# A change to a kernel

A Trainium2 kernel in raw Bass. Each change is traced through the code before it is run; then its result is given, and at the end why.

## The inputs

The reference program's inputs, by name, type and shape:

~~~text
x: float32 [128, 32, 256]
ctx_512: float32 [128, 257, 64]
L0_xattn_Wq: float32 [2048, 256]
L0_xattn_w_kc_q: float32 [16, 128, 192]
L0_xattn_w_kc_kv: float32 [16, 128, 64]
L0_xattn_W_qr: float32 [16, 192, 64]
L0_xattn_W_kr: float32 [16, 64, 64]
L0_xattn_Wo: float32 [256, 2048]
L0_attn_Wq: float32 [256, 1024]
L0_attn_Wk: float32 [256, 1024]
L0_attn_Wv: float32 [256, 2048]
L0_attn_Wg: float32 [256, 2048]
L0_attn_Ws: float32 [256, 1024]
L0_attn_Wo: float32 [2048, 256]
L0_attn_g_norm_weight: float32 [128]
L0_ffn_down_w: float32 [256, 128]
L0_ffn_down_b: float32 [128]
L0_ffn_up_w: float32 [128, 256]
L0_ffn_up_b: float32 [256]
L0_ffn_router_w: float32 [256, 8]
L0_ffn_router_b: float32 [8]
L0_ffn_shared_w1: float32 [128, 128]
L0_ffn_shared_b1: float32 [128]
L0_ffn_shared_w2: float32 [128, 128]
L0_ffn_shared_b2: float32 [128]
L0_ffn_core_w: float32 [256, 256]
L0_ffn_core_b: float32 [256]
L0_ffn_e0_w1: float32 [128, 128]
L0_ffn_e0_b1: float32 [128]
L0_ffn_e0_w2: float32 [128, 128]
L0_ffn_e0_b2: float32 [128]
L0_ffn_e1_w1: float32 [128, 256]
L0_ffn_e1_b1: float32 [256]
L0_ffn_e1_w2: float32 [256, 128]
L0_ffn_e1_b2: float32 [128]
L0_ffn_e2_w1: float32 [128, 384]
L0_ffn_e2_b1: float32 [384]
L0_ffn_e2_w2: float32 [384, 128]
L0_ffn_e2_b2: float32 [128]
L0_ffn_e3_w1: float32 [128, 512]
L0_ffn_e3_b1: float32 [512]
L0_ffn_e3_w2: float32 [512, 128]
L0_ffn_e3_b2: float32 [128]
L0_ffn_e4_w1: float32 [128, 128]
L0_ffn_e4_b1: float32 [128]
L0_ffn_e4_w2: float32 [128, 128]
L0_ffn_e4_b2: float32 [128]
L0_ffn_e5_w1: float32 [128, 256]
L0_ffn_e5_b1: float32 [256]
L0_ffn_e5_w2: float32 [256, 128]
L0_ffn_e5_b2: float32 [128]
L0_ffn_e6_w1: float32 [128, 384]
L0_ffn_e6_b1: float32 [384]
L0_ffn_e6_w2: float32 [384, 128]
L0_ffn_e6_b2: float32 [128]
L0_ffn_e7_w1: float32 [128, 512]
L0_ffn_e7_b1: float32 [512]
L0_ffn_e7_w2: float32 [512, 128]
L0_ffn_e7_b2: float32 [128]
~~~

## The kernel

This version passes the check below. Parts that the changes do not touch are left out, as marked.

~~~python
from contextlib import ExitStack
import numpy as np
import concourse.bass as bass
from concourse import mybir
F32 = mybir.dt.float32
F32R = mybir.dt.float32r
ALU = mybir.AluOpType
ACT = mybir.ActivationFunctionType
X = mybir.AxisListType.X
P = 128
B, S, D = 128, 32, 256
ROWS = B * S
NT = ROWS // P
BT = P // S
DC = D // P
EPS = 1e-5
L, H, HK, CD, CQ, R = 257, 16, 128, 64, 192, 64
# ... lines 18 to 22 left out
AH, DK, DV, M = 16, 64, 128, 64
GH = 4
NG = AH // GH
HID = [128, 256, 384, 512, 128, 256, 384, 512]
NE = len(HID)
# ... lines 28 to 32 left out
def until(eng, sem, count):
    if not (isinstance(count, int) and count <= 0):
        eng.wait_ge(sem, count)
# ... lines 36 to 43 left out
        def at(o):
            u = t + o
            if isinstance(u, int) and not 0 <= u < units:
                return None
            return u, (b + o) % group, i + (b + o) // group
# ... lines 49 to 60 left out
def row_statistics(sem, block, ctx, nc, stats, mean, rstd, half, tag, x_sb=None, x_loaded=()):
# ... lines 62 to 66 left out
    def _(dve):
        if x_sb is not None:
# ... lines 69 to 73 left out
            dve.wait_ge(stats_done, NT)
        dve.tensor_tensor(mean[:, :], stats[:, :, 1], stats[:, :, 4], ALU.add).then_inc(step_done, 1)
        dve.tensor_tensor(diff[:, :], stats[:, :, 1], stats[:, :, 4], ALU.subtract).then_inc(step_done, 1)
        dve.tensor_tensor(var[:, :], stats[:, :, 2], stats[:, :, 5], ALU.add).then_inc(step_done, 1)
        dve.wait_ge(step_done, 3)
        dve.tensor_scalar(mean[:, :], mean[:, :], 0.5, None, ALU.mult).then_inc(step_done, 1)
        dve.scalar_tensor_tensor(diff[:, :], diff[:, :], 0.25, diff[:, :], ALU.mult, ALU.mult).then_inc(step_done, 1)
        dve.tensor_scalar(var[:, :], var[:, :], 1.0 / D, EPS, ALU.mult, ALU.add).then_inc(step_done, 1)
        dve.wait_ge(step_done, 6)
        dve.tensor_tensor(var[:, :], var[:, :], diff[:, :], ALU.add).then_inc(var_done, 1)
    @block.gpsimd
    def _(pool):
        pool.wait_ge(var_done, 1)
        pool.tensor_tensor(rstd[:, :], var[:, :], half[:, 0:NT], ALU.pow).then_inc(rstd_done, 1)
def transposed_rows(nc, sem, x_sb, mean, rstd, ident, place, tag):
    RING = 4
    with ExitStack() as ctx:
# ... lines 91 to 95 left out
        def _(dve):
            def step(at):
                i, b, _ = at(0)
                until(dve, turn_done, i - RING + 1)
                dve.tensor_scalar(xn[:, b, :], x_sb[:, i, :], mean[:, bass.ds(i, 1)], rstd[:, bass.ds(i, 1)],
                                  ALU.subtract, ALU.mult).then_inc(xn_ready, 1)
# ... lines 102 to 113 left out
        def _(act):
            def step(at):
                i, b, _ = at(0)
                until(act, turn_done, i + 1)
                act.activation(place(i), turned[:, b, 0:D].rearrange("p (c b s) -> p c b s", c=DC, b=BT),
                               ACT.Copy).then_inc(place_done, 1)
            steps(act, step, NT, RING, 0, 0)
def fold_weights(nc, sem, w, hh, qmap, gmap, omap, tag, beside=None):
    with ExitStack() as ctx:
        def sb(name, shape):
            return ctx.enter_context(nc.sbuf_tensor(f"{tag}_{name}", shape, F32))
        def banks(name):
            return [ctx.enter_context(nc.psum_tensor(f"{tag}_{name}{k}", [P, 512], F32)) for k in range(2)]
# ... lines 127 to 129 left out
        loaded = [sem(f"{tag}_{n}_loaded") for n in ("q", "g", "o")]
# ... lines 131 to 137 left out
        def _(sp):
            sp.dma_start(wq[:, :, :], w["wq"][h0 * HK:(h0 + HH) * HK, :].rearrange("(h k) d -> k h d", k=HK)).then_inc(loaded[0], 16)
            sp.dma_start(wkq[:, :, :], w["wkq"][h0:h0 + HH].rearrange("h k q -> k h q")).then_inc(loaded[0], 16)
            sp.dma_start(wqr[:, :, :], w["wqr_t"][h0:h0 + HH].rearrange("h r q -> r h q")).then_inc(loaded[1], 16)
            sp.dma_start(wkr[:, :, :], w["wkr_t"][h0:h0 + HH].rearrange("h r d -> r h d")).then_inc(loaded[1], 16)
            sp.dma_start(wkv[:, :, :], w["wkv"][h0:h0 + HH].rearrange("h k d -> k h d")).then_inc(loaded[2], 16)
            sp.dma_start(wo[:, :, :], w["xwo_t"][h0 * HK:(h0 + HH) * HK, :].rearrange("(h k) d -> k h d", k=HK)).then_inc(loaded[2], 16)
        @block.tensor
        def _(pe):
            pe.wait_ge(loaded[0], 32)
            for h in range(HH):
# ... lines 149 to 154 left out
                if h == 0:
                    pe.wait_ge(loaded[1], 32)
                    pe.wait_ge(loaded[2], 32)
# ... lines 158 to 164 left out
                pe.matmul(o_ps[n][e:e + CD, 0:D], wkv[:, h, :], wo[:, h, :], start=True, stop=True).then_inc(product_done, 1)
        @block.scalar
        def _(act):
            for h in range(HH):
                n, e = h % 2, h % 2 * CD
                act.wait_ge(product_done, 3 * h + 1)
                act.activation(qmap[0][:, :, h, :], q_ps[n][0:QC, :].rearrange("p (c d) -> p c d", c=2), ACT.Copy).then_inc(q_copied, 1)
                act.wait_ge(product_done, 3 * h + 2)
                act.activation(gmap[:, :, h, :], g_ps[n][0:QC, 0:2 * CD].rearrange("p (c d) -> p c d", c=2), ACT.Copy).then_inc(g_copied, 1)
                act.wait_ge(product_done, 3 * h + 3)
                act.activation(omap[e:e + CD, h // 2, :], o_ps[n][e:e + CD, 0:D], ACT.Copy).then_inc(o_copied, 1)
# ... lines 176 to 181 left out
def make_queries(nc, sem, qmap, gmap, cos_q, sin_q, xnt, queries, tag):
    units = S // SG * NP
    with ExitStack() as ctx:
        def sb(name, shape):
            return ctx.enter_context(nc.sbuf_tensor(f"{tag}_{name}", shape, F32))
# ... lines 187 to 201 left out
        def _(act):
            def step(at):
                if at(2):
                    u, n, g = at(2)
                    for k in range(2):
# ... lines 207 to 209 left out
                        act.activation(half(turned_high, n, k), half(turned, n, k), ACT.Copy).then_inc(high_ready, 1)
                if at(1):
# ... lines 212 to 214 left out
                    act.activation(maps[n % 2][:, :, :, 0, :], map_ps[0][:, :, :, :], ACT.Copy).then_inc(map_copied[0], 1)
# ... lines 216 to 260 left out
        def _(pe):
            def step(at):
                if at(1):
# ... lines 264 to 266 left out
                    for e in range(2):
                        until(pe, map_copied[e], u)
                        for m in range(DC):
# ... lines 270 to 273 left out
                if at(0):
# ... lines 275 to 278 left out
                    for s in range(SG):
                        s_at = g * SG + s
                        for m in range(DC):
                            last = pe.matmul(query_ps[n % 2][:, s, :], maps[n % 2][:, m, s, :, :],
                                             xnt[:, m, bass.ds(s_at, 1), :], start=m == 0, stop=m == DC - 1)
                    last.then_inc(query_done, 1)
            steps(pe, step, units, NP, 1, 0)
def attend(nc, sem, w, x_sb, queries, omap, cos_k, sin_k, ident, tag, stats=None, ahead=()):
    with ExitStack() as ctx:
        def sb(name, shape):
            return ctx.enter_context(nc.sbuf_tensor(f"{tag}_{name}", shape, F32))
        def ps(name, shape):
            return ctx.enter_context(nc.psum_tensor(f"{tag}_{name}", shape, F32))
# ... lines 292 to 295 left out
        keys_high, keys_low, query_high, query_low = (
            [ctx.enter_context(nc.sbuf_tensor(f"{tag}_{name}{n}", shape, F32R)) for n in range(2)]
# ... lines 298 to 300 left out
        total = sb("total", [P, 2, 2])
# ... lines 302 to 312 left out
        names = ("cleared", "rows_cleared", "product", "swapped", "keys_ready",
                 "query0_high_ready", "query0_low_ready", "query1_high_ready", "query1_low_ready", "keys_low_ready", "keys_turned", "keys_t_ready", "scored", "peak_ready",
                 "padded", "weighed", "weights_turned", "weights_t0", "weights_t1", "summed", "inverted", "context_ready",
                 "context_turned", "context_t_ready", "projected", "added", "stats_done", "ahead_loaded")
# ... lines 317 to 321 left out
        def _(sp):
            sp.wait_ge(s["cleared"], 1)
            def step(at):
                if at(4):
                    u, n, g = at(4)
                    until(sp, s["product"], u - 3)
                    until(sp, s["swapped"], u - 3)
                    full = (LC - 1) * LN
# ... lines 330 to 336 stand in the diff
                last = pool.memset(raw[n][:, LC - 1, :], 0.0)
            last.then_inc(s["cleared"], 1)
            for t in keys:
                pool.memset(t[:, :, :, :], 0.0)
            for t in query_high + query_low:
# ... lines 342 to 344 left out
            def step(at):
# ... lines 346 to 351 left out
                if at(3):
# ... lines 353 to 356 left out
                    pool.tensor_tensor(direct[:, :, :], raw[n][:, :, :], cos_k[:, :, :], ALU.mult).then_inc(s["product"], 1)
                    pool.tensor_tensor(swap[:, :, 0:h], raw[n][:, :, h:CD], sin_k[:, :, 0:h], ALU.mult)
                    pool.tensor_tensor(swap[:, :, h:CD], raw[n][:, :, 0:h], sin_k[:, :, h:CD], ALU.mult).then_inc(s["swapped"], 1)
# ... lines 360 to 362 left out
                    for e in range(2):
                        last = pool.tensor_tensor(keys[n][0:LN, :, e, :], direct[:, :, :], swap[:, :, :], ALU.add)
# ... lines 365 to 367 left out
        def _(pe):
            def step(at):
# ... lines 370 to 382 left out
                if at(-2):
                    u, n, g = at(-2)
                    pe.wait_ge(s["context_ready"], u + 1)
                    pe.wait_ge(s["keys_low_ready"], min(u + 4, B) if isinstance(u, int) else u + 4)
# ... lines 387 to 406 left out
                if at(-2) and at(-2)[1] == BT - 1:
                    u, n, g = at(-2)
                    pe.wait_ge(s["context_t_ready"], u + 1)
                    pe.wait_ge(s["weighed"], min(u + 3, B) if isinstance(u, int) else u + 3)
                    for c in range(DC):
# ... lines 412 to 422 left out
                            last = pe.matmul(sum_ps[:, e * CD:(e + 1) * CD], weights_t[n % 2][:, e, c, :], keys[n][:, c, 0, :],
                                             start=c == 0, stop=c == LC - 1)
                    last.then_inc(s["summed"], 1)
            pe.wait_ge(s["padded"], 1)
            pe.wait_ge(s["rows_cleared"], 1)
# ... lines 428 to 435 stand in the diff
                if at(2):
                    u, n, g = at(2)
                    act.activation(of_pairs(query_high[n % 2][0:CD, 0, :]), queries[0:CD, :, :, bass.ds(u, 1)].rearrange("p a s o -> p a (s o)"),
                                   ACT.Copy).then_inc(s["query0_high_ready"], 1)
                if at(-2):
# ... lines 441 to 444 left out
                    act.activation(context_t[:, :, n, :], turn_ps[:, 0:P].rearrange("p (a s) -> p a s", a=NP), ACT.Copy).then_inc(s["context_t_ready"], 1)
                if at(2):
# ... lines 447 to 450 left out
                    act.activation(keys_high[n % 2][:, :], turn_ps[:, 0:LC * LN], ACT.Copy).then_inc(s["keys_t_ready"], 1)
                if at(0):
# ... lines 453 to 455 left out
                    act.activation(weights_t[n % 2][0:LN, 0, :, :], weight_ps[0:LN, 0, 0:LC * P].rearrange("p (c q) -> p c q", c=LC), ACT.Copy).then_inc(s["weights_t0"], 1)
                if at(1):
                    u, n, g = at(1)
                    act.wait_ge(s["peak_ready"], u + 1)
                    until(act, s["weights_turned"], u - 1)
                    until(act, s["inverted"], u - 1)
                    for e in range(2):
                        last = act.activation(weights[n % 2][:, e, 0:L], score_ps[n % 2][:, e, 0:L], ACT.Exp, bias=peak[:, n % 2, e:e + 1],
# ... lines 464 to 470 stand in the diff
                dve.memset(weights_t[n][:, :, :, :], 0.0)
                last = dve.memset(weights[n][:, :, L:LC * LN], 0.0)
            last.then_inc(s["padded"], 1)
            dve.wait_ge(s["padded"], 1)
            dve.wait_ge(s["rows_cleared"], 1)
            def step(at):
                if at(-1):
                    u, n, g = at(-1)
                    dve.wait_ge(s["weighed"], u + 1)
                    dve.reciprocal(inverse[:, n % 2, :], total[:, n % 2, :]).then_inc(s["inverted"], 1)
                if at(2):
                    u, n, g = at(2)
                    until(dve, s["scored"], u - 1)
                    mine = queries[CD:P, :, :, bass.ds(u, 1)].rearrange("p a s o -> p a (s o)")
                    dve.tensor_scalar(of_pairs(query_high[n % 2][CD:P, 1, :]), mine, 1.0, None, ALU.mult).then_inc(s["query1_high_ready"], 1)
                    dve.wait_ge(s["query1_high_ready"], u + 1)
                    dve.tensor_tensor(of_pairs(query_low[n % 2][CD:P, 1, :]), mine, of_pairs(query_high[n % 2][CD:P, 1, :].bitcast(F32)),
                                      ALU.subtract).then_inc(s["query1_low_ready"], 1)
                if at(1):
# ... lines 490 to 492 left out
                    dve.tensor_reduce(peak[:, n % 2, :], score_ps[n % 2][:, :, 0:L], X, ALU.max, negate=True).then_inc(s["peak_ready"], 1)
# ... lines 494 to 503 left out
                if at(-2) and at(-2)[1] == BT - 1:
                    u, n, g = at(-2)
                    dve.wait_ge(s["projected"], g + 1)
                    rows = x_sb[:, g, :].rearrange("p (c d) -> p c d", c=DC)
                    dve.tensor_tensor(rows, project_ps, rows, ALU.add).then_inc(s["added"], 1)
                    if stats is not None:
                        dve.wait_ge(s["added"], g + 1)
                if at(-1):
# ... lines 512 to 515 left out
                    dve.tensor_tensor(context[n % 2][:, :, :], sum_ps[:, 0:2 * CD].rearrange("p (e d) -> p e d", e=2),
                                      inverse[:, n % 2, :].unsqueeze(2).to_broadcast([P, 2, CD]), ALU.mult).then_inc(s["context_ready"], 1)
                if stats is not None and at(-2) and at(-2)[1] == BT - 1:
# ... lines 519 to 521 left out
def split_weights(sem, block, ctx, nc, w, raw, wo_split, norm_w, others, tag):
    wo = ctx.enter_context(nc.sbuf_tensor(f"{tag}_wo", [DV, AH, D], F32))
# ... lines 524 to 528 left out
    def _(sp):
        sp.dma_start(wo[:, :, :], w["awo"].rearrange("(h v) n -> v h n", v=DV)).then_inc(wo_loaded, 16)
        sp.dma_start(scaled[:, :], norm_w.rearrange("(v o) -> v o", o=1)).then_inc(wo_loaded, 16)
        for to, source in others:
            sp.dma_start(to[:, :, :], source.rearrange("(c p) n -> p c n", p=P)).then_inc(others_loaded, 16)
        sp.wait_ge(others_loaded, 16 * len(others))
    @block.gpsimd
    def _(pool):
        pool.wait_ge(wo_loaded, 32)
        pool.tensor_scalar(wo[:, :, :], wo[:, :, :], scaled[:, 0:1], 0.5, ALU.mult, ALU.mult).then_inc(wo_scaled, 1)
    @block.scalar
    def _(act):
        for k, (full, (high, low)) in enumerate(parts):
            if k == len(raw):
                act.wait_ge(wo_scaled, 1)
            act.activation(high[:, :, :], full[:, :, :], ACT.Copy).then_inc(high_ready, 1)
# ... lines 545 to 549 left out
def slot_attention(nc, sem, w, x_sb, mean, rstd, ident, mask, weights, wide, stats, tag="s"):
    units = NT * NG
    with ExitStack() as ctx:
        def sb(name, shape):
            return ctx.enter_context(nc.sbuf_tensor(f"{tag}_{name}", shape, F32))
        def ring(name, n, shape):
            return [sb(f"{name}{k}", shape) for k in range(n)]
        def ps(name, shape):
            return ctx.enter_context(nc.psum_tensor(f"{tag}_{name}", shape, F32))
        GK, GM, GV = GH * DK, GH * M, GH * DV
        wq, wk, ws, wv, wg, wo = weights
# ... lines 561 to 565 left out
        values, gate = carve(4), carve(4)
        qk = [t.rearrange("p (a j r) -> p a j r", a=2, j=2) for t in carve(2)]
        tanh, squares, heads = carve(3)
        first, second = (t.rearrange("p (e j r) -> p e j r", e=2, j=2) for t in carve(2))
        rows = sb("rows", [P, D])
        rows_t = sb("rows_t", [P, DC, P])
        rows_high, rows_low = (ctx.enter_context(nc.sbuf_tensor(f"{tag}_rows_{n}", [P, DC, P], F32R)) for n in ("high", "low"))
# ... lines 573 to 579 left out
        prob = sb("prob", [P, GM])
        total = ring("total", 2, [P, GH])
# ... lines 582 to 586 left out
        s_ps, qk_ps, vg_ps, out_ps = ps("s_ps", [P, 512]), ps("qk_ps", [P, 512]), ps("vg_ps", [P, 512]), ps("out_ps", [P, 512])
# ... lines 588 to 590 left out
        names = ("stats_done", "slots_high_ready", "slots_low_ready", "mask_exact_ready", "rows_high_ready", "rows_low_ready", "heads_high_ready", "heads_low_ready", "mask_ready", "power_ready",
                 "rows_ready", "rows_turned", "rows_t_ready", "s_done", "clipped_ready", "slots_ready",
                 "qk_done", "qk_ready", "v_done", "v_ready", "g_done", "tanh_ready", "gate_ready",
# ... lines 594 to 599 left out
        def upto(n):
            return min(n, units) if isinstance(n, int) else n
        def by_head(ap, width):
            return ap.rearrange("p (h k) -> p h k", k=width)
        def over(ap, width):
            return ap.unsqueeze(2).to_broadcast([P, GH, width])
        @block.gpsimd
        def _(pool):
            pool.memset(minus_half[:, :], -0.5).then_inc(s["power_ready"], 1)
            pool.wait_ge(s["power_ready"], 1)
            def step(at):
                if at(-1):
# ... lines 612 to 614 left out
                    pool.tensor_tensor(prob_z[:, :], prob[:, :], inv_z[n % 2][:, :], ALU.mult).then_inc(s["prob_z_ready"], 1)
# ... lines 616 to 621 left out
                    u, n, g = at(1)
                    pool.wait_ge(s["slots_high_ready"], u + 1)
                    until(pool, s["z_done"], u)
                    pool.tensor_tensor(slots_low[:, :], slots[n % 2][:, :], slots_high[:, :].bitcast(F32), ALU.subtract).then_inc(s["slots_low_ready"], 1)
                if at(2) and at(2)[1] == 0:
# ... lines 627 to 632 stand in the diff
        def _(pe):
            pe.wait_ge(s["mask_exact_ready"], 1)
            def step(at):
                if at(1):
                    u, n, g = at(1)
                    pe.wait_ge(s["rows_t_ready"], g + 1)
                    pe.wait_ge(s["rows_high_ready"], g + 1)
                    until(pe, s["inv_z_ready"], u - 1)
                    until(pe, s["clipped_ready"], u)
                    for c in range(DC):
                        last = pe.matmul(s_ps[:, 0:GM], rows_t[:, c, :], ws[:, c, n * GM:(n + 1) * GM], start=c == 0, stop=c == DC - 1)
                    last.then_inc(s["s_done"], 1)
                    until(pe, s["qk_ready"], u)
                    until(pe, s["heads_high_ready"], u - 3)
                    until(pe, s["heads_low_ready"], u - 3)
                    for a, weight in enumerate((wq, wk)):
                        for j in range(2):
                            for c in range(DC):
                                last = pe.matmul(qk_ps[:, (2 * a + j) * P:(2 * a + j + 1) * P],
                                                 weight[:, c, n * GK + j * P:n * GK + (j + 1) * P], rows_t[:, c, :],
                                                 start=c == 0, stop=c == DC - 1)
# ... lines 654 to 663 left out
                if at(0):
# ... lines 665 to 670 left out
                    pe.matmul(s_ps[:, 256:256 + GM], mask_exact[:, :], slots_low[:, :], start=True, stop=False)
                    pe.matmul(s_ps[:, 256:256 + GM], mask_exact[:, :], slots_high[:, :], start=False, stop=True).then_inc(s["z_done"], 1)
# ... lines 673 to 685 left out
                if at(1):
                    u, n, g = at(1)
                    until(pe, s["gate_ready"], u)
                    pe.wait_ge(s["rows_low_ready"], g + 1)
                    for c in range(DC):
                        last = split_product(pe, vg_ps[:, :], (rows_high[:, c, :], rows_low[:, c, :]),
                                             [half[:, c, n * GV:(n + 1) * GV] for half in wv], c == 0, c == DC - 1)
# ... lines 693 to 726 left out
                if at(2) and at(2)[1] == 0:
# ... lines 728 to 732 left out
                    last.then_inc(s["rows_turned"], 1)
# ... lines 734 to 755 left out
        def _(act):
            def step(at):
                if at(-1):
# ... lines 759 to 762 left out
                    act.activation(prob[:, :], ok[:, :], ACT.Exp).then_inc(s["prob_ready"], 1)
                if at(1):
# ... lines 765 to 767 left out
                    act.activation(qk[n % 2][:, :, :, :], qk_ps[:, :].rearrange("p (a j r) -> p a j r", a=2, j=2), ACT.Copy).then_inc(s["qk_ready"], 1)
# ... lines 769 to 777 left out
                if at(0):
# ... lines 779 to 781 left out
                    act.activation(slots_t[n % 2][:, :, :], slot_ps[:, 0:GM].rearrange("p (j r) -> p j r", j=2), ACT.Copy).then_inc(s["slots_t_ready"], 1)
                if at(1):
# ... lines 784 to 787 left out
                    act.activation(slots_high[:, :], slots[n % 2][:, :], ACT.Copy).then_inc(s["slots_high_ready"], 1)
                if at(1):
# ... lines 790 to 792 left out
                    act.activation(values[n][:, :], vg_ps[:, :], ACT.Copy).then_inc(s["v_ready"], 1)
                if at(-1):
# ... lines 795 to 797 left out
                    act.activation(prob_t[:, :, :], slot_ps[:, 0:GM].rearrange("p (j r) -> p j r", j=2), ACT.Copy).then_inc(s["prob_t_ready"], 1)
                if at(1):
                    u, n, g = at(1)
                    act.wait_ge(s["g_done"], u + 1)
                    until(act, s["gate_ready"], u)
                    act.activation(tanh[:, :], vg_ps[:, :], ACT.Tanh, scale=0.5).then_inc(s["tanh_ready"], 1)
# ... lines 804 to 810 stand in the diff
                    act.wait_ge(s["heads_turned"], u + 1)
                    until(act, s["projected"], u)
                    until(act, s["heads_low_ready"], u)
                    act.activation(heads_high[:, :, :], qk_ps[:, :].rearrange("p (h r) -> p h r", h=GH), ACT.Copy).then_inc(s["heads_high_ready"], 1)
            steps(act, step, units, NG, 2, 2)
        @block.vector
        def _(dve):
            dve.tensor_scalar(mask_exact[:, :], mask[:, :], 1.0, None, ALU.mult).then_inc(s["mask_exact_ready"], 1)
            dve.tensor_scalar(mask_q[:, :], mask[:, :], float(DK) ** -0.5, None, ALU.mult).then_inc(s["mask_ready"], 1)
            dve.wait_ge(s["mask_ready"], 1)
            def step(at):
                if at(-4) and at(-4)[1] == NG - 1:
                    dve.wait_ge(s["added"], at(-4)[2] + 1)
                if at(-1):
# ... lines 825 to 828 left out
                    dve.tensor_tensor(ok[:, :], slot_ps[:, 256:256 + GM], inv_z[n % 2][:, :], ALU.mult).then_inc(s["ok_ready"], 1)
                    dve.wait_ge(s["ok_ready"], u + 1)
                    dve.tensor_reduce(peak[:, :], by_head(ok[:, :], M), X, ALU.max).then_inc(s["peak_ready"], 1)
# ... lines 832 to 836 left out
                if at(1):
# ... lines 838 to 840 left out
                    dve.tensor_scalar(slots[n % 2][:, :], s_ps[:, 0:GM], -32.0, 32.0, ALU.max, ALU.min).then_inc(s["clipped_ready"], 1)
                if at(-1):
                    u, n, g = at(-1)
                    dve.wait_ge(s["prob_ready"], u + 1)
                    dve.tensor_reduce(total[n % 2][:, :], by_head(prob[:, :], M), X, ALU.add).then_inc(s["total_ready"], 1)
                if at(-2):
                    u, n, g = at(-2)
                    dve.wait_ge(s["total_ready"], u + 1)
                    dve.scalar_tensor_tensor(eps_sum[:, :], total[n % 2][:, :], EPS, total[n % 2][:, :], ALU.mult, ALU.mult).then_inc(s["eps_ready"], 1)
# ... lines 850 to 852 left out
                    dve.scalar_tensor_tensor(mean_sq[:, :], square_sum[:, :], 1.0 / DV, eps_sum[:, :], ALU.mult, ALU.add).then_inc(s["mean_sq_ready"], 1)
                if at(0):
# ... lines 855 to 857 left out
                    dve.tensor_tensor(first[:, :, :, :], pair_ps[:, :, 0:2 * P].rearrange("p e (j r) -> p e j r", j=2),
                                      mask_q[:, :].unsqueeze(1).unsqueeze(1).to_broadcast([P, 2, 2, P]), ALU.mult).then_inc(s["first_ready"], 1)
                    dve.wait_ge(s["z_done"], u + 1)
                    until(dve, s["prob_z_ready"], u - 1)
                    dve.reciprocal(inv_z[n % 2][:, :], s_ps[:, 256:256 + GM]).then_inc(s["inv_z_ready"], 1)
                if at(-2):
                    u, n, g = at(-2)
                    dve.wait_ge(s["root_ready"], u + 1)
                    dve.wait_ge(s["gate_ready"], u + 1)
                    until(dve, s["heads_turned"], u)
                    for h in range(GH):
# ... lines 869 to 883 stand in the diff
                    until(dve, s["head_done"], u)
                    dve.tensor_tensor(second[:, :, :, :], pair_ps[:, :, 0:2 * P].rearrange("p e (j r) -> p e j r", j=2),
                                      mask[:, :].unsqueeze(1).unsqueeze(1).to_broadcast([P, 2, 2, P]), ALU.mult).then_inc(s["second_ready"], 1)
                if at(-3) and at(-3)[1] == NG - 1:
                    u, n, g = at(-3)
                    dve.wait_ge(s["projected"], u + 1)
                    dve.tensor_tensor(x_sb[:, g, :], out_ps[:, 0:D], x_sb[:, g, :], ALU.add).then_inc(s["added"], 1)
                if at(3) and at(3)[1] == 0:
                    u, n, g = at(3)
                    until(dve, s["rows_turned"], g)
                    dve.tensor_scalar(rows[:, :], x_sb[:, g, :], mean[:, bass.ds(g, 1)], rstd[:, bass.ds(g, 1)],
                                      ALU.subtract, ALU.mult).then_inc(s["rows_ready"], 1)
            steps(dve, step, units, NG, 3, 4)
def route(nc, sem, w, rows_t, coef, mix, w2, b1, ident, experts_loaded, w1, w1_split, tag="r"):
    groups = NT // TG
    with ExitStack() as ctx:
        def sb(name, shape):
            return ctx.enter_context(nc.sbuf_tensor(f"{tag}_{name}", shape, F32))
# ... lines 902 to 913 stand in the diff
        b2_to = sb("b2_to", [NE + 1, NE + 2])
        gelu_b1 = sb("gelu_b1", [P, NCH])
        spread = sb("spread", [P, NCH, NE + 2])
        flat_ps = [ps(f"flat_ps{n}", [P, 512]) for n in range(2)]
        logit_ps = [ps(f"logit_ps{n}", [P, 512]) for n in range(2)]
        mix_ps = ps("mix_ps", [P, 512])
        names = ("loaded", "w1_high_ready", "w1_low_ready", "flat_done", "flat_ready", "logit_done", "logit_ready",
                 "w2_scaled", "chain", "shifted", "exp_done", "gap_ready", "ratio_done", "cleared", "gelu_done",
# ... lines 922 to 934 stand in the diff
        def _(pool):
            pool.memset(spread[:, :, :], 0.0).then_inc(s["cleared"], 1)
            pool.wait_ge(s["w1_high_ready"], 1)
            pool.tensor_tensor(w1_split[1][:, :, :], w1[:, :, :], w1_split[0][:, :, :].bitcast(F32), ALU.subtract).then_inc(s["w1_low_ready"], 1)
        @block.tensor
        def _(pe):
            pe.wait_ge(s["loaded"], 16 * 6)
            def step(at):
                if at(0):
                    u, n, g = at(0)
                    until(pe, s["flat_ready"], u - 1)
                    for c in range(DC):
                        last = pe.matmul(flat_ps[n][0:NE, :], router_w[:, c, :], rows_t[:, c, bass.ds(u * TG * P, TG * P)],
                                         start=c == 0, stop=c == DC - 1)
                    last.then_inc(s["flat_done"], 1)
                if at(-1):
# ... lines 951 to 953 left out
                    for k in range(TG):
                        last = pe.transpose(logit_ps[n][:, k * NE:(k + 1) * NE], flat[n][:, k, :], ident[0:NE, 0:NE])
# ... lines 956 to 958 left out
            pe.matmul(mix_ps[0:NE + 2, 0:FL], b2_to[:, :], b2[:, :], start=True, stop=False)
            for c in range(NCH):
                last = pe.matmul(mix_ps[0:NE + 2, 0:FL], spread[:, c, :], w2[:, c + 1, :], start=False, stop=c == NCH - 1)
            last.then_inc(s["mix_done"], 1)
        @block.scalar
        def _(act):
            act.wait_ge(experts_loaded, 48)
            act.activation(gelu_b1[:, :], b1[:, 1:NCH + 1], ACT.Gelu).then_inc(s["gelu_done"], 1)
            def step(at):
# ... lines 968 to 970 left out
                act.activation(flat[n][:, :, :], flat_ps[n][0:NE, :].rearrange("e (k r) -> e k r", k=TG), ACT.Copy).then_inc(s["flat_ready"], 1)
            steps(act, step, groups, 2, 0, 0, loop=False)
            act.activation(w1_split[0][:, :, :], w1[:, :, :], ACT.Copy).then_inc(s["w1_high_ready"], 1)
            act.wait_ge(s["shifted"], 1)
            act.activation(prob[:, :, :], logits[:, :, :], ACT.Exp).then_inc(s["exp_done"], 1)
# ... lines 976 to 978 left out
            act.activation(mix[:, :], mix_ps[0:NE + 2, 0:FL], ACT.Copy).then_inc(s["mix_ready"], 1)
        @block.vector
        def _(dve):
            link = [0]
            def then(ins):
                link[0] += 1
                ins.then_inc(s["chain"], 1)
                dve.wait_ge(s["chain"], link[0])
            dve.wait_ge(s["loaded"], 16 * 6)
            dve.wait_ge(experts_loaded, 48)
            dve.tensor_scalar(w2[:, 0, :], w2[:, 0, :], 0.1, None, ALU.mult).then_inc(s["w2_scaled"], 1)
            then(dve.scalar_tensor_tensor(router_b[:, :], cost[:, :], -COST_LAMBDA, router_b[:, :], ALU.mult, ALU.add))
            dve.wait_ge(s["gelu_done"], 1)
            dve.wait_ge(s["cleared"], 1)
            for c in range(NCH):
                e = CHUNK_EXPERT[c]
                dve.tensor_scalar(spread[:, c, e:e + 1], gelu_b1[:, c:c + 1], -1.0, None, ALU.mult)
            dve.tensor_copy(spread[:, :, NE], gelu_b1[:, :]).then_inc(s["spread_ready"], 1)
            def step(at):
                u, n, g = at(0)
                dve.wait_ge(s["logit_done"], u + 1)
                dve.tensor_tensor(logits[:, bass.ds(u * TG, TG), :], logit_ps[n][:, 0:TG * NE].rearrange("p (k e) -> p k e", e=NE),
                                  router_b[:, :].unsqueeze(1).to_broadcast([P, TG, NE]), ALU.add).then_inc(s["logit_ready"], 1)
            steps(dve, step, groups, 2, 0, 0, loop=False)
            dve.wait_ge(s["logit_ready"], groups)
            def each(ap):
                return ap.unsqueeze(2).to_broadcast([P, NT, NE])
            then(dve.tensor_reduce(peak[:, :], logits[:, :, :], X, ALU.max))
            dve.tensor_tensor(logits[:, :, :], logits[:, :, :], each(peak[:, :]), ALU.subtract).then_inc(s["shifted"], 1)
            dve.wait_ge(s["exp_done"], 1)
# ... lines 1009 to 1027 stand in the diff
            then(dve.reciprocal(g_first[:, :], total[:, :]))
            then(dve.tensor_tensor(g_second[:, :], ratio[:, :], g_first[:, :], ALU.mult))
            dve.tensor_tensor(is_first[:, :, :], is_first[:, :, :], each(g_first[:, :]), ALU.mult)
            dve.tensor_tensor(is_second[:, :, :], is_second[:, :, :], each(g_second[:, :]), ALU.mult)
            dve.memset(coef[:, :, NE + 1], 0.1)
            then(dve.tensor_tensor(coef[:, :, NE], g_first[:, :], g_second[:, :], ALU.add))
            then(dve.tensor_tensor(coef[:, :, 0:NE], is_first[:, :, :], is_second[:, :, :], ALU.add))
def experts(nc, sem, out, x_sb, rows_t, coef, mix, w1, w2, b1, dense, dense_loaded, ident, tag="e"):
    CH = NCH + 1
    TR = TG * P
    units = NT // TG * CH
    NEX = NE + 1
# ... lines 1040 to 1043 left out
    with ExitStack() as ctx:
        def sb(name, shape):
            return ctx.enter_context(nc.sbuf_tensor(f"{tag}_{name}", shape, F32))
        def ps(name):
            return ctx.enter_context(nc.psum_tensor(f"{tag}_{name}", [P, 512], F32))
# ... lines 1049 to 1052 left out
        gelu_x = sb("gelu_x", [P, DC, TR])
        coef_now = sb("coef_now", [P, TG, NE + 2])
        coef_t = sb("coef_t", [NE + 2, TG, P])
# ... lines 1056 to 1066 left out
        def _(sp):
# ... lines 1068 to 1071 left out
            steps(sp, step, NT // TG, 2, 0, 0)
            sp.wait_ge(s["stored"], 16 * NT // TG)
        @block.gpsimd
        def _(pool):
            pool.wait_ge(dense_loaded, 16 * len(dense))
            pool.tensor_tensor(bias[:, :], bias[:, :], bias2[:, :], ALU.add).then_inc(s["bias_ready"], 1)
            pool.wait_ge(s["bias_ready"], 1)
            pool.tensor_tensor(x_sb[:, :, :], x_sb[:, :, :], bias[:, :].unsqueeze(1).to_broadcast([P, NT, D]), ALU.add).then_inc(s["bias_added"], 1)
        @block.tensor
        def _(pe):
            pe.wait_ge(dense_loaded, 16 * len(dense))
            def step(at):
# ... lines 1084 to 1115 left out
                if at(-2) and at(-2)[1] == CH - 1:
# ... lines 1117 to 1119 left out
                    pe.wait_ge(s["gelu_h_ready"], min(g + 2, NT // TG) if isinstance(g, int) else g + 2)
# ... lines 1121 to 1147 left out
        def _(act):
            act.wait_ge(dense_loaded, 16 * len(dense))
            def step(at):
# ... lines 1151 to 1155 left out
                if at(3) and at(3)[1] == 0:
# ... lines 1157 to 1159 left out
                    act.activation(gelu_high[:, :], gelu_h[:, :], ACT.Copy).then_inc(s["gelu_high_ready"], 1)
# ... lines 1161 to 1173 left out
        def _(dve):
            dve.wait_ge(s["bias_added"], 1)
            def step(at):
# ... lines 1177 to 1199 left out
                if at(-2) and at(-2)[1] == CH - 1:
                    u, n, g = at(-2)
                    for r in range(2):
                        dve.wait_ge(s["out_done"], 2 * g + r + 1)
                        rows = x_sb[:, bass.ds(g * TG + 2 * r, 2), :]
                        dve.tensor_tensor(rows, (out_ps, h_ps)[r][:, :].rearrange("p (k d) -> p k d", k=2), rows, ALU.add).then_inc(s["x_ready"], 1)
                if at(8) and at(8)[1] == 0:
                    u, n, g = at(8)
                    until(dve, s["coef_turned"], g)
                    dve.tensor_scalar(coef_now[:, :, :], coef[:, bass.ds(g * TG, TG), :], 1.0, None, ALU.mult).then_inc(s["coef_ready"], 1)
                if at(5) and at(5)[1] == 0:
# ... lines 1211 to 1213 left out
                    dve.tensor_copy(coef_t[:, :, :], turn_ps[0:NE + 2, :].rearrange("p (k r) -> p k r", k=TG)).then_inc(s["coef_t_ready"], 1)
            steps(dve, step, units, CH, 8, 2)
CONSTANTS = {
    "ident": [P, P], "mask": [P, P], "minus_half": [P, NT],
# ... lines 1218 to 1221 left out
def perceiver_block(nc, w, out):
    with ExitStack() as ctx:
# ... lines 1224 to 1231 left out
        x_sb = ctx.enter_context(nc.sbuf_tensor("x_sb", [P, NT, D], F32))
        mean = ctx.enter_context(nc.sbuf_tensor("mean", [P, NT], F32))
        rstd = ctx.enter_context(nc.sbuf_tensor("rstd", [P, NT], F32))
        stats = ctx.enter_context(nc.sbuf_tensor("stats", [P, NT, 6], F32))
        const = {n: ctx.enter_context(nc.sbuf_tensor(n, shape, F32)) for n, shape in CONSTANTS.items()}
        ident, minus_half = const["ident"], const["minus_half"]
        wide = ctx.enter_context(nc.sbuf_tensor("wide", [P, DC * ROWS], F32))
        assert DC * ROWS == 2 * DC * AH * DV
        wv, wg = (wide[:, k * DC * AH * DV:(k + 1) * DC * AH * DV].rearrange("p (c n) -> p c n", c=DC) for k in range(2))
        with ExitStack() as one:
            def sb(name, shape):
                return one.enter_context(nc.sbuf_tensor(name, shape, F32))
            rotation = {n: sb(n, shape) for n, shape in ROTATIONS.items()}
            x_loaded, const_loaded = [sem(f"x_loaded{j}") for j in range(4)], sem("const_loaded")
            with nc.Block() as block:
                @block.sync
                def _(sp):
                    rows = w["x"].rearrange("b s d -> (b s) d").rearrange("(i p) d -> p i d", p=P)
                    q = NT // len(x_loaded)
# ... lines 1251 to 1253 left out
                def _(act):
                    for n, to in (const | rotation).items():
                        act.dma_start(to[:], w[n]).then_inc(const_loaded, 16)
                    act.wait_ge(const_loaded, 16 * len(const | rotation))
# ... lines 1258 to 1265 stand in the diff
                    if hh == 0:
                        fold_weights(nc, sem, w, hh, qmap, gmap, omap, f"f{hh}", beside=lambda block, ctx: row_statistics(
                            sem, block, ctx, nc, stats, mean, rstd, minus_half, "n1", x_sb, x_loaded))
                        transposed_rows(nc, sem, x_sb, mean, rstd, ident,
# ... lines 1270 to 1274 left out
                attend(nc, sem, w, x_sb, queries, omap, rotation["cos_k"], rotation["sin_k"], ident, f"a{hh}",
                       stats=stats if last else None, ahead=slot_weights if last else ())
        semaphores_end()
        with ExitStack() as rest:
            def sb(name, shape):
                return rest.enter_context(nc.sbuf_tensor(name, shape, F32))
            with ExitStack() as two:
                def halves(name, shape):
                    return [two.enter_context(nc.sbuf_tensor(f"{name}_{half}", shape, F32R)) for half in ("high", "low")]
                wv_split, wg_split, wo_split = halves("wv", [P, DC, AH * DV]), halves("wg", [P, DC, AH * DV]), halves("wo", [DV, AH, D])
                wq, wk, ws = (two.enter_context(nc.sbuf_tensor(n, [P, DC, AH * DK], F32)) for n in ("wq", "wk", "ws"))
                with ExitStack() as temporary, nc.Block() as block:
                    row_statistics(sem, block, temporary, nc, stats, mean, rstd, minus_half, "n2")
                    split_weights(sem, block, temporary, nc, w, [(wv, wv_split), (wg, wg_split)], wo_split, w["norm_w"],
# ... lines 1289 to 1293 left out
            dense = bias, bias2, down_w, down_b, core_w, up_w = (
                sb("bias", [P, D]), sb("bias2", [P, D]), sb("down_w", [P, DC, FL]), sb("down_b", [P, 1]),
                sb("core_w", [P, DC, D]), sb("up_w", [P, D]))
            experts_loaded, dense_loaded = sem("experts_loaded"), sem("dense_loaded")
            with ExitStack() as temporary, nc.Block() as block:
                row_statistics(sem, block, temporary, nc, stats, mean, rstd, minus_half, "n3")
                @block.sync
                def _(sp):
# ... lines 1302 to 1308 left out
                    sp.dma_start(bias[:, :], w["core_b"].partition_broadcast(P)).then_inc(dense_loaded, 16)
                    sp.dma_start(bias2[:, :], w["up_b"].partition_broadcast(P)).then_inc(dense_loaded, 16)
            rows_t = wide[:, :].rearrange("p (c r) -> p c r", c=DC)
            coef, mix = sb("coef", [P, NT, NE + 2]), sb("mix", [NE + 2, FL])
            transposed_rows(nc, sem, x_sb, mean, rstd, ident,
                            lambda i: rows_t[:, :, bass.ds(i * P, P)].rearrange("p c (b s) -> p c b s", b=BT), "t3")
            route(nc, sem, w, rows_t, coef, mix, w2, b1, ident, experts_loaded, w1, w1_split)
            experts(nc, sem, out, x_sb, rows_t, coef, mix, w1_split, w2, b1, dense, dense_loaded, ident)
def constants():
    f32 = np.float32
    def tables(length, dim):
        inv = f32(1.0) / np.power(f32(10000.0), np.arange(0, dim, 2, dtype=f32) / f32(dim))
        f = np.arange(length, dtype=f32)[:, None] * inv[None, :].astype(f32)
        return np.repeat(np.sin(f), 2, axis=-1), np.repeat(np.cos(f), 2, axis=-1)
    row = np.arange(P)
    sin_k, cos_k = (np.concatenate([a[:L], np.zeros((LC * LN - L, CD), f32)]).reshape(LC, LN, CD).transpose(1, 0, 2)
                    for a in tables(L, CD))
    sign = np.where(np.arange(CD) < CD // 2, f32(-1), f32(1))
    sin_q, cos_q = (a.reshape(S, 2, QC).transpose(2, 1, 0) for a in tables(S, CQ))
    out = {
        "ident": np.eye(P), "minus_half": np.full((P, NT), -0.5),
# ... lines 1330 to 1336 stand in the diff
    return {n: np.ascontiguousarray(a, dtype=f32) for n, a in out.items()}
def lay_out(i):
    names = ["shared"] + [f"e{e}" for e in range(NE)]
    return {
        "x": i["x"], "ctx": i["ctx_512"],
# ... lines 1342 to 1344 left out
        "awq": i["L0_attn_Wq"], "awk": i["L0_attn_Wk"], "aws": i["L0_attn_Ws"], "awv": i["L0_attn_Wv"],
        "awg": i["L0_attn_Wg"], "awo": i["L0_attn_Wo"], "norm_w": i["L0_attn_g_norm_weight"],
        **{n: i[f"L0_ffn_{n}"] for n in ("router_w", "router_b", "down_w", "down_b", "core_w", "core_b", "up_w", "up_b")},
        "w1": np.concatenate([i[f"L0_ffn_{e}_w1"] for e in names], axis=1),
        "b1": np.concatenate([i[f"L0_ffn_{e}_b1"] for e in names]).reshape(-1, P).T,
        "w2": np.concatenate([i[f"L0_ffn_{e}_w2"] for e in names]),
        "b2": np.stack([i[f"L0_ffn_{e}_b2"] for e in names[1:] + names[:1]]),
    }
def kernel(**inputs):
# ... lines 1354 to 1356 left out
    inputs = {n: np.asarray(a) for n, a in inputs.items()}
    arrays, w = {}, {}
    for name, a in {**lay_out(inputs), **constants()}.items():
        arrays[f"in_{name}"] = np.ascontiguousarray(a)
        w[name] = nc.dram_tensor(f"in_{name}", a.shape, F32, kind="ExternalInput").ap()
    out = nc.dram_tensor("out", [B, S, D], F32, kind="ExternalOutput").ap()
# ... lines 1363 to 1365 left out
~~~

## The check

Each version is built for the chip and then run in the instruction-level simulator with its race detector on. The run must end, and the outputs must be finite and agree with the reference within bounds. A version can fail by a data race, a semaphore race, a deadlock, NaN or inf, wrong values, a read of memory that it has not written, or a refusal by the build. The simulator fills memory that was never written with NaN and refuses most reads of bytes that still belong to an earlier tile. The race detector takes semaphore waits and drains, with what follows from them, as order. Queue order serves between TensorE's matmuls and transposes, except in the row-tile case below; on another engine it does not order a compute instruction's write after an earlier compute instruction's read, whatever the distance. It also counts as data races, when nothing orders them, two engines on one PSUM bank and 32-partition quadrant, reads included; two matmuls from different row tiles of one tiling mode into one bank and quadrant; and two Pool instructions in which different Q7 cores both read or both write the same 16 partitions, the cores being counted from each operand's start partition. A wait on an engine's compute instruction covers its earlier compute instructions. Most reads of SBUF or PSUM bytes last written under another tensor's name are refused, padding included.

## Change 1, to the kernel above

~~~diff
--- before.py
+++ after.py
@@ -330,7 +330,11 @@
                     kv = w["ctx"][bass.ds(u, 1), :, :]
                     sp.dma_start(raw[n][:, 0:LC - 1, :], kv[:, 0:full, :].rearrange("o (c p) d -> p (o c) d", p=LN)).then_inc(raw_loaded[n], 16)
                     sp.dma_start(raw[n][0:L - full, LC - 1, :], kv[:, full:L, :].rearrange("o p d -> p (o d)")).then_inc(raw_loaded[n], 16)
+                if at(0) and isinstance(at(0)[0], int) and at(0)[0] < len(ahead):
+                    to, source = ahead[at(0)[0]]
+                    sp.dma_start(to, source).then_inc(s["ahead_loaded"], 16)
             steps(sp, step, B, 4, 4, 0)
+            until(sp, s["ahead_loaded"], 16 * len(ahead))
         @block.gpsimd
         def _(pool):
             for n in range(4):
@@ -428,8 +432,6 @@
             steps(pe, step, B, 4, 2, 2)
         @block.scalar
         def _(act):
-            for to, source in ahead:
-                act.dma_start(to, source).then_inc(s["ahead_loaded"], 16)
             act.wait_ge(s["padded"], 1)
             act.wait_ge(s["rows_cleared"], 1)
             def step(at):
@@ -464,7 +466,6 @@
                                               accum_out=total[:, n % 2, e:e + 1])
                     last.then_inc(s["weighed"], 1)
             steps(act, step, B, 4, 2, 2)
-            until(act, s["ahead_loaded"], 16 * len(ahead))
         @block.vector
         def _(dve):
             for n in range(2):
@@ -627,6 +628,7 @@
                     u, n, g = at(2)
                     pool.wait_ge(s["rows_t_ready"], g + 1)
                     pool.wait_ge(s["rows_high_ready"], g + 1)
+                    pool.wait_ge(s["rows_high_ready"], g + 1)
                     pool.tensor_tensor(rows_low[:, :, :], rows_t[:, :, :], rows_high[:, :, :].bitcast(F32), ALU.subtract).then_inc(s["rows_low_ready"], 1)
             steps(pool, step, units, NG, 2, 2)
         @block.tensor
@@ -804,7 +806,6 @@
                 if at(2) and at(2)[1] == 0:
                     u, n, g = at(2)
                     act.wait_ge(s["rows_turned"], g + 1)
-                    act.activation(rows_high[:, :, :], s_ps[:, 0:D].rearrange("p (c r) -> p c r", c=DC), ACT.Copy).then_inc(s["rows_high_ready"], 1)
                     act.activation(rows_t[:, :, :], s_ps[:, 0:D].rearrange("p (c r) -> p c r", c=DC), ACT.Copy).then_inc(s["rows_t_ready"], 1)
                 if at(-2):
                     u, n, g = at(-2)
@@ -869,15 +870,19 @@
                         col = slice(h * DV, (h + 1) * DV)
                         last = dve.scalar_tensor_tensor(heads[:, col], head_ps[:, col], root[:, h:h + 1], gate[n][:, col], ALU.mult, ALU.mult)
                     last.then_inc(s["heads_ready"], 1)
-                if at(1):
-                    u, n, g = at(1)
-                    dve.wait_ge(s["tanh_ready"], u + 1)
-                    dve.scalar_tensor_tensor(gate[n][:, :], tanh[:, :], 1.0, vg_ps[:, :], ALU.add, ALU.mult).then_inc(s["gate_ready"], 1)
+                if at(2) and at(2)[1] == 0:
+                    u, n, g = at(2)
+                    dve.wait_ge(s["rows_turned"], g + 1)
+                    dve.tensor_copy(rows_high[:, :, :], s_ps[:, 0:D].rearrange("p (c r) -> p c r", c=DC)).then_inc(s["rows_high_ready"], 1)
                 if at(-2):
                     u, n, g = at(-2)
                     dve.wait_ge(s["heads_high_ready"], u + 1)
                     dve.tensor_tensor(heads_low[:, :, :], qk_ps[:, :].rearrange("p (h r) -> p h r", h=GH),
                                       heads_high[:, :, :].bitcast(F32), ALU.subtract).then_inc(s["heads_low_ready"], 1)
+                if at(1):
+                    u, n, g = at(1)
+                    dve.wait_ge(s["tanh_ready"], u + 1)
+                    dve.scalar_tensor_tensor(gate[n][:, :], tanh[:, :], 1.0, vg_ps[:, :], ALU.add, ALU.mult).then_inc(s["gate_ready"], 1)
                 if at(-1):
                     u, n, g = at(-1)
                     dve.wait_ge(s["second_done"], u + 1)
@@ -902,12 +907,11 @@
         def ps(name, shape):
             return ctx.enter_context(nc.psum_tensor(f"{tag}_{name}", shape, F32))
         router_w, router_b, cost = sb("router_w", [P, DC, NE]), sb("router_b", [P, NE]), sb("cost", [P, NE])
-        lower = sb("lower", [P, NE, NE])
+        falling = sb("falling", [P, NE])
         flat = [sb(f"flat{n}", [NE, TG, P]) for n in range(2)]
         logits, prob = sb("logits", [P, NT, NE]), sb("prob", [P, NT, NE])
         peak, total, inverse = (sb(n, [P, NT]) for n in ("peak", "total", "inverse"))
-        above, same = sb("above", [P, NT, NE, NE]), sb("same", [P, NT, NE, NE])
-        rank, is_first, is_second, picked = (sb(n, [P, NT, NE]) for n in ("rank", "is_first", "is_second", "picked"))
+        is_first, is_second = sb("is_first", [P, NT, NE]), sb("is_second", [P, NT, NE])
         p_first, p_second, gap, ratio, g_first, g_second = (
             sb(n, [P, NT]) for n in ("p_first", "p_second", "gap", "ratio", "g_first", "g_second"))
         b2 = sb("b2", [NE + 1, FL])
@@ -922,13 +926,12 @@
                  "spread_ready", "mix_done", "mix_ready")
         s = {n: sem(f"{tag}_{n}") for n in names}
         block = ctx.enter_context(nc.Block())
-        shape4 = [P, NT, NE, NE]
         @block.sync
         def _(sp):
             sp.dma_start(router_w[:, :, :], w["router_w"].rearrange("(c p) e -> p c e", p=P)).then_inc(s["loaded"], 16)
             for t, n in ((router_b, "router_b"), (cost, "cost")):
                 sp.dma_start(t[:, :], w[n].partition_broadcast(P)).then_inc(s["loaded"], 16)
-            sp.dma_start(lower[:, :, :], w["lower"].partition_broadcast(P)).then_inc(s["loaded"], 16)
+            sp.dma_start(falling[:, :], w["falling"].partition_broadcast(P)).then_inc(s["loaded"], 16)
             sp.dma_start(b2[:, :], w["b2"]).then_inc(s["loaded"], 16)
             sp.dma_start(b2_to[:, :], w["b2_to"]).then_inc(s["loaded"], 16)
         @block.gpsimd
@@ -1009,19 +1012,14 @@
             then(dve.tensor_reduce(total[:, :], prob[:, :, :], X, ALU.add))
             then(dve.reciprocal(inverse[:, :], total[:, :]))
             then(dve.tensor_tensor(prob[:, :, :], prob[:, :, :], each(inverse[:, :]), ALU.mult))
-            mine = prob[:, :, :].unsqueeze(3).to_broadcast(shape4)
-            other = prob[:, :, :].unsqueeze(2).to_broadcast(shape4)
-            dve.tensor_tensor(above[:, :, :, :], other, mine, ALU.is_gt)
-            then(dve.tensor_tensor(same[:, :, :, :], other, mine, ALU.is_equal))
-            then(dve.tensor_tensor(same[:, :, :, :], same[:, :, :, :], lower[:, :, :].unsqueeze(1).to_broadcast(shape4), ALU.mult))
-            then(dve.tensor_tensor(above[:, :, :, :], above[:, :, :, :], same[:, :, :, :], ALU.add))
-            then(dve.tensor_reduce(rank[:, :, :], above[:, :, :, :], X, ALU.add))
-            dve.tensor_scalar(is_first[:, :, :], rank[:, :, :], 0.0, None, ALU.is_equal)
-            then(dve.tensor_scalar(is_second[:, :, :], rank[:, :, :], 1.0, None, ALU.is_equal))
-            then(dve.tensor_tensor(picked[:, :, :], prob[:, :, :], is_first[:, :, :], ALU.mult))
-            then(dve.tensor_reduce(p_first[:, :], picked[:, :, :], X, ALU.add))
-            then(dve.tensor_tensor(picked[:, :, :], prob[:, :, :], is_second[:, :, :], ALU.mult))
-            then(dve.tensor_reduce(p_second[:, :], picked[:, :, :], X, ALU.add))
+            for best, p_best in ((is_first, p_first), (is_second, p_second)):
+                then(dve.tensor_reduce(p_best[:, :], prob[:, :, :], X, ALU.max))
+                then(dve.tensor_tensor(best[:, :, :], prob[:, :, :], each(p_best[:, :]), ALU.is_equal))
+                then(dve.tensor_tensor(best[:, :, :], best[:, :, :], falling[:, :].unsqueeze(1).to_broadcast([P, NT, NE]), ALU.mult))
+                then(dve.tensor_reduce(total[:, :], best[:, :, :], X, ALU.max))
+                then(dve.tensor_tensor(best[:, :, :], best[:, :, :], each(total[:, :]), ALU.is_equal))
+                if best is is_first:
+                    then(dve.scalar_tensor_tensor(prob[:, :, :], best[:, :, :], -2.0, prob[:, :, :], ALU.mult, ALU.add))
             dve.tensor_tensor(gap[:, :], p_second[:, :], p_first[:, :], ALU.subtract).then_inc(s["gap_ready"], 1)
             dve.wait_ge(s["ratio_done"], 1)
             then(dve.tensor_scalar(total[:, :], ratio[:, :], 1.0, None, ALU.add))
@@ -1258,8 +1256,7 @@
             xnt = wide[:, :].rearrange("p (c s b) -> p c s b", c=DC, s=S)
             queries = sb("queries", [P, NP, S, B])
             gmap, omap = sb("gmap", [QC, 2, HH, CD]), sb("omap", [P, NP, D])
-            slot_weights = [(to, w[n].rearrange("(c p) n -> p c n", p=P))
-                            for n, to in (("awv", wv), ("awg", wg))]
+            slot_weights = [(to[:, c, :], w[n][c * P:(c + 1) * P, :]) for n, to in (("awv", wv), ("awg", wg)) for c in range(DC)]
             for hh in range(2):
                 with ExitStack() as half:
                     qmap = [half.enter_context(nc.sbuf_tensor(f"qmap{hh}_{part}", [QC, 2, HH, D], F32R)) for part in ("high", "low")]
@@ -1330,7 +1327,7 @@
         "mask": (row[:, None] // S == row[None, :] // S) & (row[:, None] <= row[None, :]),
         "cos_k": cos_k, "sin_k": sin_k * sign, "cos_q": cos_q,
         "cost": [2 * FL * h for h in HID],
-        "lower": np.tril(np.ones((NE, NE)), -1),
+        "falling": np.arange(NE, 0, -1),
         "b2_to": [[float(k == NE + (e == NE)) for k in range(NE + 2)] for e in range(NE + 1)],
         "sin_q": np.stack([sin_q[:, 1], -sin_q[:, 0]], axis=1),
     }
~~~

### Trace

1. Hunks in order.
 - `attend`, SP: ahead DMAs move into `step`, with a final `until` on `ahead_loaded`.
 - `attend`, ACT: the ahead loop and its final `until` go.
 - `slot_attention`, Pool: one more wait on `rows_high_ready`.
 - `slot_attention`, ACT: the write of `rows_high` from `s_ps` goes; `rows_t` stays.
 - `slot_attention`, DVE: a `tensor_copy` from `s_ps[:, 0:D]` to `rows_high` is added; the gate instruction moves below `heads_low`.
 - `route`: `lower`, `above`, `same`, `rank`, `picked` go; `falling` comes; the ranking becomes two argmax passes.
 - `perceiver_block`: `slot_weights` becomes one entry per (matrix, c).
 - `constants`: `lower` becomes `falling`.

2. Ahead DMAs. `len(ahead)` is 2 * DC = 4. Each `to[:, c, :]` is [128, 2048], and its source `w[n][c * P:(c + 1) * P, :]` is [128, 2048], so shapes agree and the pieces are disjoint. They go out only where `at(0)[0]` is a Python int 0 to 3, and the last wait needs 64. If the trips t = 0..3 were run with a register, none would be issued and SP would wait for ever. The body of `steps` is left out.
 - In `transposed_rows`, `until(dve, turn_done, i - RING + 1)` has count -3 at trip 0, and `until` drops non-positive counts only for ints. This suggests that the first group is unrolled, but does not prove it.
 - A deadlock here stays possible and unproven. For the first half `ahead` is empty and `until(..., 0)` is skipped.

3. Do those DMAs overwrite live data? `wv` and `wg` are views of `wide`, which held `xnt`. The removed ACT loop issued its DMAs at the very start of the same block; the new ones come later, after SP's `cleared` wait. `attend` is not passed `xnt`. One semaphore with four DMAs is awaited only at its full 64, which is the full count that the Trainium skill's DMA page asks for. Nothing suspicious remains beyond step 2.

4. `rows_high`, SBUF side. Who still reads the old group when DVE writes group g? PE reads it in the at(1) products, and Pool reads it for `rows_low`.
 - At t = 4g - 2, PE runs at(1) for unit 4g - 1, the last of group g - 1, and then the at(2) transposes that raise `rows_turned` to g + 1.
 - DVE has `dve.wait_ge(s["rows_turned"], g + 1)`, and a wait on one PE instruction covers earlier ones.
 - Pool's older `rows_low` is covered too, since PE does `pe.wait_ge(s["rows_low_ready"], g + 1)` for group g - 1 before those products.
 - Readers of the new data wait on `rows_high_ready`: Pool (twice, harmlessly) and PE by `pe.wait_ge(s["rows_high_ready"], g + 1)`.
 The SBUF accesses are ordered.

5. `rows_high`, PSUM side. `s_ps` is [P, 512] fp32, 2 KiB per partition, one bank. After the change two engines read its columns 0 to 255 on all four quadrants:
 - ACT: `act.wait_ge(s["rows_turned"], g + 1)`, then `rows_t` from `s_ps[:, 0:D]`.
 - DVE: `dve.wait_ge(s["rows_turned"], g + 1)`, then `rows_high` from `s_ps[:, 0:D]`.
 Both are released by the same PE increment. Does anything order one after the other?

6. First trip that has work, t = -2, g = 0. ACT: at(1) is unit -1, so None; at(-2) and at(-1) are None; at(2) = (0, 0, 0). ACT waits `rows_turned` >= 1 and reads. DVE: its at(3) work for unit 0 was at t = -3, and at t = -2 it waits `rows_turned` >= 1 and reads. No wait on `rows_t_ready` appears before the DVE copy, and no wait on `rows_high_ready` appears before ACT's read. The two reads start together on one bank.

7. A middle trip, t = 2, g = 1.
 - For ACT before DVE, DVE would need to have waited, directly or by a chain of waits through other engines, on an ACT instruction at or after `rows_t`. ACT's next increment after it is `heads_high_ready` for unit 0, and DVE waits on that one below the copy. DVE's `tanh_ready` wait for this step also moved below it, and tanh precedes `rows_t` on ACT anyway.
 - For DVE before ACT, ACT would need a wait, direct or by a chain through other engines, on the copy or on something DVE did after it. ACT's tanh uses `until(act, s["gate_ready"], u)` with u = 3, which is met by unit 2's gate, one step earlier.
 - Both still hang on `rows_turned` >= 2 alone.
 The same pattern holds at the last group, g = 31, t = 122.

8. Does the hardware tolerate two reads? The Trainium skill's PSUM page counts a ScalarE read with a VectorE read on one bank and quadrant as a collision, with wrong data in the readers, and the check counts reads too. In the version before, both reads were ACT instructions, so this pairing did not exist. This suspicion is not closed.

9. Moved gate. DVE now waits `heads_high_ready` for unit t - 2 before the gate of unit t + 1. `heads_high` needs `heads_turned`, which needs `heads_ready`, issued earlier in the same DVE step. On ACT, tanh for t + 1 precedes `heads_high` and needs only the previous gate. The PE lines between are left out, so a cycle through PE, or one through the new `rows_turned` wait, cannot be excluded; the printed lines show none.

10. Operand legality: VectorE reads one PSUM tensor input of fp32 and writes 128 partitions of SBUF into an F32R tile. Views are [P, 2, 128] on both sides. Nothing in the Trainium skill forbids it.

11. `route`. Six DMAs still raise `loaded`: router_w, router_b, cost, falling, b2, b2_to, giving 96 = 16 * 6. `falling` is 8..1.
 - Pass one: max of `prob`, equality mask, times `falling`, max, equality. Ties leave the lowest index only, since non-winners hold 0 or a smaller weight and the maximum is at least 1.
 - `prob` then loses 2 at the winner and becomes negative, so pass two finds the second.
 - Each instruction goes through `then`, so scratch `total` is ordered, and it is rewritten from `ratio` later. `gap` reads p_first and p_second after their waits.
 Values agree with the rank form, and SBUF use shrinks.

12. Weighing: the unordered ACT and DVE reads of the `s_ps` bank (steps 5 to 8) follow from printed lines and occur on every trip with a new group. The possible deadlock of step 2 would come earlier in the run, but rests on an unseen body and the evidence leans against it. The forecast is a data race on a PSUM bank.

Verdict before the run: it fails with a data race (chance of passing: 4 in 100).

### Result

The version failed with a data race.

~~~text
PsumBankConflict: PSUM bank conflict (core 0): Activation READ(s_s_ps) and the earlier DVE READ(s_s_ps) both use PSUM bank 0, partitions 0-31, and nothing orders them: the earlier instruction is DVE instruction #2637 and engine Activation is only synchronized with DVE instructions through #2636.
Prior Instruction I-7957 : DVE TensorCopy wait:S[s_rows_turned]>=1 out=[dt.float32r@s_rows_high_set:[[256, 128], [1, 256]]] in=[dt.float32@s_s_ps_set:[[512, 128], [1, 256]]]  update:S[s_rows_high_ready]++1
Current Instruction I-7517 : ACT Activation wait:S[s_rows_turned]>=1 out=[dt.float32@s_rows_t_set:[[256, 128], [1, 256]]] in=[dt.float32@s_s_ps_set:[[512, 128], [1, 256]], 0, 1, 0] func=ActivationFunctionType.Copy  update:S[s_rows_t_ready]++1
~~~

## Trying a fix

Steps 5 to 7 found this fault: the message's Activation READ is `rows_t`, its DVE READ the new `rows_high` copy, both on `s_s_ps` bank 0 and both released by `s_rows_turned` >= 1. The copy needs a wait on `rows_t_ready`, which ACT already raises.

~~~diff
--- before.py
+++ after.py
@@ -874,4 +874,5 @@
                     u, n, g = at(2)
                     dve.wait_ge(s["rows_turned"], g + 1)
+                    dve.wait_ge(s["rows_t_ready"], g + 1)
                     dve.tensor_copy(rows_high[:, :, :], s_ps[:, 0:D].rearrange("p (c r) -> p c r", c=DC)).then_inc(s["rows_high_ready"], 1)
                 if at(-2):
~~~

The DVE read now follows ACT's completed read, and PE waits for both copies before it writes the bank again. The new wait adds little deadlock risk: on ACT `rows_t` follows tanh, which needs only the previous gate, and precedes `heads_high`. The message names a `slot_attention` instruction, so the run likely got past `attend`. What remains is a fault hidden in unprinted PE lines around the moved gate, or in `route`. Chance of passing: 86 in 100.

The patched version passed the check.

The run confirms that one wait on `rows_t_ready` orders the two reads, and that the build and values pass; no hunk was tested alone, and the patched version was not run on a chip. It cures the fault and gives up the overlap of the two copies. Copying from `rows_t` in SBUF after the same wait should also serve, since this copy would then leave the bank alone. The forecast's "needs only the previous gate" is false: tanh also waits for `g_done`.

## Why change 1 failed

The deciding rule is the check's: two engines on one bank and 32-partition quadrant, reads included, must be ordered. The PSUM page of the Trainium skill says the same of the hardware. In the kernel before the change both copies were ACT instructions, so these two reads came from one engine.

A chip would be harmed whenever the two reads overlap: that page measured a ScalarE read with a VectorE read raising `PSUM_COLLISION`, with readers mostly getting wrong data. This kernel on a chip: not run.

The trace in hindsight. Steps 5 to 8 decided it and hold. In step 9, "needs only the previous gate" says too little: tanh also waits on PE by the printed `act.wait_ge(s["g_done"], u + 1)`; the verdict does not rest on it. Recounted and agreeing: 4 ahead entries and a wait of 64, 32 groups with the last at t = 122, the middle trip t = 2 with `rows_turned` at 2, and 96 for `loaded`.

Step 2 rested on the unseen body of `steps`. Its possible deadlock is settled: the patched version keeps those DMAs and the final wait, and ends. Step 9 leaned on left-out PE lines; the patched version keeps the gate below `heads_low` and ends, so no deadlock arises there. The routing of step 11 also stands unchanged in the patched version.

To carry over. When one of two copies out of a PSUM bank moves to another engine, look for an order between the two reads, from a wait or a chain of waits: a shared wait on the producer does not order one read after the other, and a ScalarE read and a VectorE read of one bank and quadrant collide when they overlap in time.
